# A change to a kernel

A Trainium2 kernel in raw Bass. Each change is traced through the code before it is run; then its result is given, and at the end why.

## The inputs

From the reference program:

~~~python
kernel_name = 'mk_adj_resnorm_d2_adj_r2_8bcbf5'
~~~

The reference program's inputs, by name, type and shape:

~~~text
x: float32 [512, 128]
adj: int32 [512, 512]
L0_gnn_edge_table: float32 [262144, 128]
L0_gnn_w_ih: float32 [384, 128]
L0_gnn_w_hh: float32 [384, 128]
L0_gnn_b_ih: float32 [384]
L0_gnn_b_hh: float32 [384]
L1_gnn_W: float32 [4, 128, 32]
L1_gnn_a: float32 [4, 64, 1]
~~~

## The kernel

This version passes the check below. Parts that the changes do not touch are left out, as marked.

~~~python
from contextlib import ExitStack
import concourse.bass as bass
from concourse import mybir
F32 = mybir.dt.float32
F16 = mybir.dt.float16
BF16 = mybir.dt.bfloat16
U32 = mybir.dt.uint32
I32 = mybir.dt.int32
ALU = mybir.AluOpType
ACT = mybir.ActivationFunctionType
P = 128
EPS = 1e-5
# ... lines 13 to 24 stand in the diff
    _, NH, D = w_gat.shape
    G = 4
    NBUF = 2
    NGROUP = N // G
    AHEAD = 2
    HV = H + NH
    assert H == P and NH * D == H and Q == 4
    with ExitStack() as ctx:
        def sb(name, shape, dt=F32):
            return ctx.enter_context(nc.sbuf_tensor(name, shape, dt))
        def ps(name, shape, dt=F32):
            return ctx.enter_context(nc.psum_tensor(name, shape, dt))
        def sem(name):
            return ctx.enter_context(nc.semaphore(name))
# ... lines 39 to 51 left out
        ident = sb("ident", [P, P])
        ident16 = sb("ident16", [P, P], F16)
        upper16 = sb("upper16", [P, P], F16)
        upto16 = sb("upto16", [P, P], F16)
        step16 = sb("step16", [P, N], F16)
        headmask = sb("headmask", [P, NH])
# ... lines 58 to 70 stand in the diff
        adj16 = sb("adj16", [P, N], F16)
        ones16 = sb("ones16", [P, 1], F16)
        adj_turn = sb("adj_turn", [P, Q - 1, N], F16)
        deg16 = sb("deg16", [P, Q], F16)
# ... lines 75 to 77 left out
        most = sb("most", [P, 1])
        both = sb("both", [P, 2])
# ... lines 80 to 88 stand in the diff
        eprod = sb("eprod", [P, NC, H])
        empty = sb("empty", [P, Q])
        empty16 = sb("empty16", [P, Q], F16)
# ... lines 92 to 113 left out
        eps_col = sb("eps_col", [P, 2])
        spread = sb("spread", [P, Q])
# ... lines 116 to 129 stand in the diff
        y2 = sb("y2", [P, Q, H])
        out_sb = sb("out_sb", [P, Q, H])
        adj_f = sb("adj_f", [P, Q, N])[:]
        negm = sb("negm", [P, Q, N])[:]
        adjT = sb("adjT", [P, Q, N])[:]
# ... lines 135 to 153 left out
        u3 = upper_half(u_parts[:].rearrange("p t n k -> p (t n k)")).rearrange("p (t n k) -> p t n k", t=Q, k=3)
        h3 = upper_half(h_parts[:].rearrange("p s t h -> p (s t h)")).rearrange("p (s t h) -> p s t h", s=3, t=Q)
        wa = wcat[:, H:H + 2 * NH]
        bank = [ps(f"bank{k}", [P, 512])[:] for k in range(8)]
# ... lines 158 to 162 left out
        sel_bank = [bank[2], bank[3]]
# ... lines 164 to 167 left out
        idx_bank = bank[7]
        proj_bank = [bank[5 + g][:, 0:2 * (H + 2 * NH)].rearrange("p (t f) -> p t f", t=2) for g in range(2)]
        z_bank = bank[4]
# ... lines 171 to 215 stand in the diff
        s_idxp = sem("s_idxp"); s_idx = sem("s_idx"); s_edge = [sem(f"s_edge{c}") for c in range(NC)]
        s_xres = sem("s_xres"); s_xlo = sem("s_xlo")
        s_xT = sem("s_xT")
        s_abd = sem("s_abd"); s_wap = sem("s_wap"); s_wa = sem("s_wa")
        s_sq = sem("s_sq"); s_totp = sem("s_totp"); s_flag = sem("s_flag"); s_emp = sem("s_emp"); s_emp16 = sem("s_emp16")
        s_rrp = sem("s_rrp"); s_rr = sem("s_rr"); s_new = sem("s_new")
        s_xg = sem("s_xg"); s_xgc = sem("s_xgc"); s_ep = sem("s_ep"); s_agg = sem("s_agg"); s_aggT = sem("s_aggT")
        s_gr = sem("s_gr"); s_gn = sem("s_gn"); s_gz = sem("s_gz"); s_tr = sem("s_tr"); s_tz = sem("s_tz")
        s_npre = sem("s_npre"); s_tn = sem("s_tn"); s_var = sem("s_var"); s_rstd = sem("s_rstd"); s_x1 = sem("s_x1"); s_yT = sem("s_yT"); s_yp = sem("s_yp"); s_hnp = sem("s_hnp"); s_hn = sem("s_hn"); s_brz = sem("s_brz")
        s_cmp = sem("s_cmp"); s_wcc = sem("s_wcc")
        s_x1Tp = sem("s_x1Tp"); s_x1T = sem("s_x1T"); s_proj = sem("s_proj"); s_u = sem("s_u"); s_u3 = sem("s_u3")
        s_h = sem("s_h"); s_hres = sem("s_hres"); s_hlo = sem("s_hlo")
        s_meanp = sem("s_meanp"); s_eps = sem("s_eps"); s_std = sem("s_std"); s_x1n = sem("s_x1n")
        s_z = sem("s_z"); s_zr = sem("s_zr"); s_zs = sem("s_zs"); s_zT = sem("s_zT"); s_zf = sem("s_zf"); s_zm = sem("s_zm")
        s_mT = sem("s_mT"); s_zd = sem("s_zd"); s_pe = sem("s_pe"); s_hg = sem("s_hg"); s_vals = sem("s_vals")
        s_num = sem("s_num"); s_rcp = sem("s_rcp"); s_hp = sem("s_hp"); s_y = sem("s_y"); s_o = sem("s_o")
        s_dv = sem("s_dv"); s_out = sem("s_out")
        s_T = [sem(f"s_T{b}") for b in range(NBUF)]; s_adjf = sem("s_adjf"); s_adjTp = sem("s_adjTp")
        s_adjT = sem("s_adjT"); s_prod = sem("s_prod"); s_acol = sem("s_acol"); s_dagg = sem("s_dagg")
        s_daggc = sem("s_daggc"); s_wide = sem("s_wide"); s_neg = sem("s_neg"); s_hc = sem("s_hc"); s_v = sem("s_v")
        s_e = sem("s_e"); s_p = sem("s_p"); s_pt = sem("s_pt"); s_ptc = sem("s_ptc"); s_att = sem("s_att")
        s_ri = sem("s_ri"); s_dd = sem("s_dd")
# ... lines 238 to 242 left out
        def _(sp):
# ... lines 244 to 255 left out
            with sp.If(sparse == 0):
# ... lines 257 to 259 left out
                with sp.Fori(0, NGROUP // NBUF - 1) as it:
                    for b in range(NBUF):
                        sp.wait_ge(s_prod, it * NBUF + b + 1)
                        src = T_v[bass.ds((it * NBUF + b + NBUF) * G, G)].rearrange("i p f -> p i f")
                        sp.dma_start(T_buf[:, b], src).then_inc(s_T[b], 16)
# ... lines 265 to 272 left out
        def _(pool):
            pool.wait_ge(s_c0, 4)
            nc.gpsimd.affine_select(out=upper16[:], in_=upper16[:], compare_op=ALU.is_ge, fill=1.0, base=0,
                                    pattern=[[-1, P]], channel_multiplier=1).then_inc(s_ctri, 1)
            nc.gpsimd.affine_select(out=ident16[:], in_=ident16[:], compare_op=ALU.not_equal, fill=1.0, base=0,
                                    pattern=[[-1, P]], channel_multiplier=1).then_inc(s_cid, 1)
            nc.gpsimd.affine_select(out=ident[:], in_=ident[:], compare_op=ALU.not_equal, fill=1.0, base=0,
# ... lines 280 to 288 stand in the diff
                           allow_small_or_imprecise_dtypes=True).then_inc(s_cidx, 1)
            nc.gpsimd.affine_select(out=headmask[:], in_=headmask[:], compare_op=ALU.is_ge, fill=0.0, base=0,
                                    pattern=[[-D, NH]], channel_multiplier=1).then_inc(s_cmask, 1)
            pool.wait_ge(s_rw0, 1)
            nc.gpsimd.iota(row_w[:].rearrange("p (t f) -> p t f", t=Q)[:, :, 0:NH], [[0, Q], [0, NH]], base=1,
                           channel_multiplier=1, allow_small_or_imprecise_dtypes=True).then_inc(s_rw, 1)
            pool.wait_ge(s_cmask, 1)
            nc.gpsimd.affine_select(out=headmask[:], in_=headmask[:], compare_op=ALU.is_ge, fill=0.0, base=D - 1,
                                    pattern=[[D, NH]], channel_multiplier=-1).then_inc(s_head, 1)
# ... lines 298 to 305 left out
            with pool.If(sparse == 0):
                pool.wait_ge(s_adjT, Q)
                with pool.Fori(0, NGROUP // 2) as it:
                    for par in range(2):
                        pool.wait_ge(s_dagg, it * 2 + AHEAD)
                        src = adjT.rearrange("p j (q i) -> p j q i", q=Q)[:, :, :, bass.ds(it * 2 + par, 1)]
                        nc.gpsimd.tensor_copy(acol[:, par].unsqueeze(3), src).then_inc(s_acol, 1)
# ... lines 313 to 315 left out
        def _(act):
            act.dma_start(columns_sb[:], columns).then_inc(s_cols, 16)
            act.wait_ge(s_pad, 1)
            nc.scalar.activation(warm[:, 1:2], warm[:, 0:1], ACT.Tanh)
            def bits(t):
                act.wait_ge(s_adj[t], 16)
                dst, src = (adj16[:], adj_i[:, 0]) if t == 0 else (adj_turn[:, t - 1], adj_t[:, t - 1])
                nc.scalar.activation(dst, src, ACT.Square, accum_out=tot_in[:, 3, t:t + 1]).then_inc(s_bits, 1)
            def keep_degree(t):
                if t > 0:
                    act.wait_ge(s_degp, t)
                    src = degree_bank[:, t:t + 1]
                else:
                    act.wait_ge(s_bits, Q)
                    src = tot_in[:, 3, 0:1]
                nc.scalar.copy(deg16[:, t:t + 1], src).then_inc(s_deg, 1)
# ... lines 332 to 334 left out
                nc.scalar.activation(posm[:, t], rank_banks[t % 2], ACT.Identity, bias=tot_in[:, 1, t:t + 1]).then_inc(s_posT, 1)
            def sums(t):
# ... lines 337 to 343 stand in the diff
            bits(2)
            keep_degree(2)
            positions(1)
            bits(3)
            keep_degree(3)
            positions(2)
# ... lines 350 to 355 stand in the diff
            nc.scalar.activation(a_bd[:, 1], headmask[:], ACT.Copy, scale=a_col[:, 1:2]).then_inc(s_abd, 1)
            sums(0)
# ... lines 358 to 360 left out
                .then_inc(s_hn, 1)
            sums(2)
# ... lines 363 to 369 stand in the diff
            act.wait_ge(s_brz, 1)
            def gates(g):
                ts = slice(2 * g, 2 * g + 2)
# ... lines 373 to 392 left out
            def keep_x1T():
                act.wait_ge(s_x1Tp, 1)
                nc.scalar.copy(x1T, tiles4[3]).then_inc(s_x1T, 1)
            act.wait_ge(s_flag, 1)
            sparse = act.value_load(flag[0:1, 0:1], min_val=0, max_val=1)
            with act.If(sparse == 1):
                def keep_agg(g):
                    act.wait_ge(s_agg, g + 1)
                    nc.scalar.copy(aggT[:, 2 * g:2 * g + 2].rearrange("h t p -> h (t p)"), bank[6][:, 0:2 * P])\
                        .then_inc(s_aggT, 1)
                keep_xr(2)
                keep_agg(0)
# ... lines 405 to 411 stand in the diff
                scaled_h(0, h_parts[:, 0], s_h)
                gates(1)
                ready(ACT.Sqrt, 2)
                deviation(1)
# ... lines 416 to 422 stand in the diff
                for j in range(Q):
                    act.wait_ge(s_adjTp, j + 1)
                    nc.scalar.copy(adjT[:, j], bank[4 + j % 2]).then_inc(s_adjT, 1)
                nc.scalar.copy(aggT[:, Q - 1, P - 1:P], ident[:, 0:1]).then_inc(s_daggc, AHEAD)
                with act.Fori(0, NGROUP // 2) as it:
                    for par in range(2):
                        act.wait_ge(s_dagg, it * 2 + par + 1 + AHEAD)
                        dst = aggT[:, :, bass.ds(it * 2 + par, 1)]
                        nc.scalar.copy(dst, bank[6 + par][:, 0:G].unsqueeze(2)).then_inc(s_daggc, 1)
# ... lines 432 to 444 left out
        def _(pe):
            def base(t):
# ... lines 447 to 462 left out
            def ranks(t):
# ... lines 464 to 466 left out
                for k in range(Q):
                    mm = nc.tensor.matmul(rank_banks[t % 2][:, k * P:N], adj_turn[:, t - 1, k * P:(k + 1) * P], step16[:, 0:N - k * P],
# ... lines 469 to 478 stand in the diff
                    else:
# ... lines 480 to 491 stand in the diff
                done = sum(len(cs) for cs in IDX[:e + 1])
                pe.wait_ge(s_col, done)
                if e > 0:
                    pe.wait_ge(s_idx, e)
                for c in IDX[e]:
# ... lines 497 to 513 stand in the diff
                else:
                    pe.wait_ge(s_xgc, k - 1)
                for jb in range(Q):
                    for s in range(3):
                        nc.tensor.matmul(x_bank[k % 2][:, i * P:(i + 1) * P], cols_at(jb, c), x3[:, s, jb],
# ... lines 519 to 527 stand in the diff
                for c in XGROUP[k]:
                    source_rows(c)
                target_rows(k)
            def hidden(k, at, ts):
                pe.wait_ge(s_deg, Q - 1)
                pe.wait_ge(s_xT, 16)
                pe.wait_ge(s_whh, 16)
                cols = slice(ts.start * P, ts.stop * P)
                return nc.tensor.matmul(at[:, cols], whhT[:, k], xT[:, ts.start:ts.stop].rearrange("h t p -> h (t p)"),
                                        start=(ts.start == 0), stop=(k == 2), skip_group_check=True)
            def gates(g):
# ... lines 539 to 543 left out
                pe.wait_ge(s_col, NC)
# ... lines 545 to 566 left out
            pe.wait_ge(s_ones, 2)
# ... lines 568 to 570 left out
            pe.wait_ge(s_cid, 2)
# ... lines 572 to 574 left out
            base(1)
            pe.wait_ge(s_step, 2)
            ranks(1)
            select(0)
            select(1)
# ... lines 580 to 586 stand in the diff
            index(1)
            degrees(3)
# ... lines 589 to 618 stand in the diff
            pe.wait_ge(s_abd, 1)
            pe.wait_ge(s_col, NC)
# ... lines 621 to 631 left out
            pe.wait_ge(s_ones, 3)
# ... lines 633 to 638 left out
            with pe.If(sparse == 1):
                def aggregate(g):
                    if g == 0:
                        pe.wait_ge(s_flag, 1)
# ... lines 643 to 658 stand in the diff
                source_rows(4)
                pe.wait_ge(s_aggT, 1)
                gates(0)
# ... lines 662 to 668 stand in the diff
                aggregate(1)
                pe.wait_ge(s_aggT, 2)
# ... lines 671 to 673 left out
                def edge_logits(g):
                    pe.wait_ge(s_u3, g + 1)
                    if g == 0:
                        pe.wait_ge(s_xgc, len(XGROUP))
                    for c in range(NC):
                        at = z_at(c)
                        for jb in range(2 * g, 2 * g + 2):
                            mm = nc.tensor.matmul(at, cols_at(jb, c), u3[:, jb, 0:NH].rearrange("p n k -> p (n k)"),
                                                  start=(g == 0 and c == 0 and jb == 0), stop=False, skip_group_check=True)
# ... lines 683 to 692 stand in the diff
                def gather_h(g, s, chunks):
                    for c in chunks:
                        for jb in range(2 * g, 2 * g + 2):
                            mm = nc.tensor.matmul(hg_at(c), cols_at(jb, c), h3[:, s, jb],
                                                  start=(g == 0 and s == 0 and c % 4 == 0 and jb == 0), stop=False,
                                                  skip_group_check=True)
                    return mm
                def add_mean(g):
                    for t in range(2 * g, 2 * g + 2):
                        for s in range(3):
                            mm = nc.tensor.matmul(mean_bank, part512[:], h3[:, s, t], start=(t == 0 and s == 0),
                                                  stop=(t == Q - 1 and s == 2), skip_group_check=True)
# ... lines 705 to 715 stand in the diff
                pe.wait_ge(s_tz, 2)
# ... lines 717 to 770 stand in the diff
                for j in range(Q):
                    if j >= 2:
                        pe.wait_ge(s_adjT, j - 1)
                    for q in range(Q):
                        src = adj_f[:, q].rearrange("p (s j) -> p j s", j=Q)[:, j]
# ... lines 776 to 820 left out
        def _(dve):
            chain = [0]
            def link(ins):
                chain[0] += 1
                ins.then_inc(s_dv, 1)
                dve.wait_ge(s_dv, chain[0])
            nc.vector.memset(upper16[:], 0.0).then_inc(s_c0, 1)
            nc.vector.memset(ident16[:], 0.0).then_inc(s_c0, 1)
            nc.vector.memset(ident[:], 0.0).then_inc(s_c0, 1)
            nc.vector.memset(headmask[:], 1.0).then_inc(s_c0, 1)
            nc.vector.memset(warm[:], 0.0).then_inc(s_pad, 1)
            nc.vector.memset(row_w[:], 0.0).then_inc(s_rw0, 1)
            nc.vector.memset(ones16[:], 1.0).then_inc(s_one, 1)
            nc.vector.memset(ones_f[:], 1.0).then_inc(s_ones, 1)
            nc.vector.memset(ones_adj[:], 1.0).then_inc(s_ones, 1)
            nc.vector.memset(part128[:], 1.0 / P).then_inc(s_ones, 1)
            nc.vector.memset(step16[:, P:N], 1.0).then_inc(s_step, 1)
# ... lines 838 to 842 left out
            nc.vector.memset(margin[:, :, 2:3], -0.75)
# ... lines 844 to 858 stand in the diff
            dve.wait_ge(s_ones, 3)
            def keep_base(t):
                dve.wait_ge(s_base, t + 1)
                nc.vector.tensor_tensor(tot_in[:, 0:3, t], base_bank, margin[:, min(t, 1)], ALU.add).then_inc(s_basec, 1)
# ... lines 863 to 866 left out
            def row_onehot(t):
# ... lines 868 to 879 stand in the diff
                                        want.unsqueeze(1).broadcast_to([P, Q, P]), ALU.is_equal).then_inc(s_col, 1)
            def edge_index(e):
# ... lines 882 to 888 stand in the diff
                if k == 1:
                    dve.wait_ge(s_x, 16)
                    nc.vector.tensor_tensor(x_parts[:, 1], x_il, x3[:, 0], ALU.subtract).then_inc(s_xres, 1)
                else:
                    dve.wait_ge(s_xres, 1)
                    nc.vector.tensor_tensor(x_parts[:, 2], x_parts[:, 1], x3[:, 1], ALU.subtract).then_inc(s_xlo, 1)
            dve.wait_ge(s_adj[0], 16)
            nc.vector.tensor_tensor_scan(prefix[:], ones_adj[:], adj_i[:, 0], 0.0, ALU.mult, ALU.add).then_inc(s_scan, 1)
# ... lines 897 to 908 left out
            dve.wait_ge(s_toff, Q)
# ... lines 910 to 912 left out
            col_onehot(2)
            edge_index(1)
# ... lines 915 to 935 stand in the diff
            dve.wait_ge(s_totp, 1)
            link(nc.vector.tensor_copy(totals[:], bank[6][:, 0:2 * Q]))
            nc.vector.tensor_reduce(most[:], totals[:, 0:Q], AX, ALU.max)
            link(nc.vector.tensor_reduce(both[:], totals[:].rearrange("p (k t) -> p k t", k=2), AX, ALU.add))
            link(nc.vector.tensor_tensor(same[:], both[:, 0:1], both[:, 1:2], ALU.is_equal))
            nc.vector.scalar_tensor_tensor(flag[:], most[:], float(CAP), same[:], ALU.is_le, ALU.mult).then_inc(s_flag, 1)
# ... lines 942 to 949 stand in the diff
                ts = slice(2 * g, 2 * g + 2)
                dve.wait_ge(s_tr, g + 1)
                dve.wait_ge(s_hn, 1)
                link(nc.vector.scalar_tensor_tensor(g_t[:, ts], g_r[:, ts], 1.0, hn_sb[:, ts], ALU.add, ALU.mult))
# ... lines 954 to 956 left out
            def mixed(g, link):
# ... lines 958 to 962 left out
                nc.vector.tensor_tensor(yT[:, ts], g_t2[:, ts], g_t[:, ts], ALU.subtract).then_inc(s_yT, 1)
# ... lines 964 to 967 left out
            def moments(g, link):
# ... lines 969 to 974 left out
                if g == 0:
                    link(ins)
                    nc.vector.tensor_scalar(epsv[:, 0:2], mv[:, 0:2, 1], 4 * EPS, None, ALU.add).then_inc(s_var, 1)
# ... lines 978 to 999 left out
            def finish():
# ... lines 1001 to 1005 left out
                for n in range(Q):
                    nc.vector.tensor_scalar(out_sb[:, n], y2[:, n], mv[:, n, 0:1], rstd[:, n:n + 1],
                                            ALU.subtract, ALU.mult).then_inc(s_o, 1)
# ... lines 1009 to 1011 left out
            with dve.If(sparse == 1):
                def product(k):
                    c = ORDER[k]
                    dve.wait_ge(s_xgc, group_of(c) + 1)
                    dve.wait_ge(s_edge[c], 16)
                    nc.vector.tensor_tensor(eprod[:, c], edge[:, c], xg_at(c), ALU.mult).then_inc(s_ep, 1)
# ... lines 1018 to 1023 left out
                def split_h(g):
                    ts = slice(2 * g, 2 * g + 2)
                    dve.wait_ge(s_h, g + 1)
                    nc.vector.tensor_tensor(h_parts[:, 1, ts], h_parts[:, 0, ts], h3[:, 0, ts], ALU.subtract).then_inc(s_hres, 1)
                    dve.wait_ge(s_hres, g + 1)
                    nc.vector.tensor_tensor(h_parts[:, 2, ts], h_parts[:, 1, ts], h3[:, 1, ts], ALU.subtract).then_inc(s_hlo, 1)
                for k in range(5):
                    product(k)
                gated(0)
                product(5)
                product(6)
# ... lines 1035 to 1041 stand in the diff
                split_h(0)
                gated(1)
                normalise(0)
                mixed(1, link)
                moments(1, link)
                keep_u(1)
                split_u(1)
                split_h(1)
# ... lines 1050 to 1075 stand in the diff
                                            (bank[0], bank[7], bank[1])[b][:, 0:n * P]
                                            .rearrange("p (c n d) -> p c n d", c=n, n=NH),
                                            vals[:, cs, H:HV].unsqueeze(3).broadcast_to([P, n, NH, D]), ALU.mult)\
                        .then_inc(s_vals, 1)
                def reciprocals(k):
                    dve.wait_ge(s_num, k + 1)
# ... lines 1082 to 1090 left out
                for q in range(Q):
                    own = x1n[:].rearrange("p n (q d) -> p n q d", q=Q)[:, :, q]
                    ins = nc.vector.scalar_tensor_tensor(own, mean_bank.rearrange("p (n d) -> p n d", n=NH), empty[:, q:q + 1],
# ... lines 1094 to 1104 left out
            with dve.Else():
# ... lines 1106 to 1127 left out
                with dve.Fori(0, Q) as t:
                    at = [0]
# ... lines 1130 to 1135 left out
                    for n in range(NH):
                        ins = nc.vector.tensor_tensor(vm[:, n], bank[n],
# ... lines 1138 to 1162 left out
def kernel(**inputs):
# ... lines 1164 to 1170 left out
    N, H = x.shape
    Q = N // P
    NH, _, D = w_gat.shape
# ... lines 1174 to 1198 left out
~~~

## The check

Each version is built for the chip and then run in the instruction-level simulator with its race detector on. The run must end, and the outputs must be finite and agree with the reference within bounds. A version can fail by a data race, a semaphore race, a deadlock, NaN or inf, wrong values, a read of memory that it has not written, or a refusal by the build. The simulator fills memory that was never written with NaN and refuses most reads of bytes that still belong to an earlier tile.

## Change 1, to the kernel above

~~~diff
--- before.py
+++ after.py
@@ -13,12 +13,13 @@
 SLOPE = 0.2
 NEG = -1e30
 AX = mybir.AxisListType.X
-CAP = 320
-NC = 10
-ORDER = (0, 1, 2, 3, 8, 4, 5, 6, 7, 9)
-IDX = ((0,), (1,), (2, 3), (8,), (4, 5), (6, 7), (9,))
-XGROUP = ((0, 1), (2, 3), (8,), (4, 5), (6, 7), (9,))
-PAIRW = 2 * CAP + 64
+CAP = 288
+TAIL = CAP - 2 * P
+NC = 9
+MIX = 8
+ORDER = (0, 1, 2, 8, 3, 4, 5, 6, 7)
+IDX = ((0,), (1,), (2, 3), (4, 5), (6, 7), (8,))
+XGROUP = ((0, 1), (2, 3), (8,), (4, 5), (6, 7))
 def build_gnn(nc, x, x_turned, adj, adj_first, adj_turned, edge_table, w_hh, w_ih, w_gat, w_gat_turned, columns, out):
     N, H = x.shape
     Q = N // P
@@ -58,13 +59,12 @@
         ones_f = sb("ones_f", [P, P])
         ones_adj = sb("ones_adj", [P, N], F16)
         slot_mid = sb("slot_mid", [P, CAP], F16)
-        slot_mix = sb("slot_mix", [P, 2, 64], F16)
+        slot_mix = sb("slot_mix", [P, Q, TAIL], F16)
         slot0 = sb("slot0", [P, CAP], F16)
         jcol = sb("jcol", [P, Q], F16)
         icol = sb("icol", [P, 1], BF16)
-        VS = 3 * P
-        V0 = 64
-        tile_off = sb("tile_off", [P, 2])
+        fold = sb("fold", [P, TAIL])
+        tile_off = sb("tile_off", [P, 1])
         row_w = sb("row_w", [P, Q * 20], F16)
         warm = sb("warm", [1, 8])
         prefix = sb("prefix", [P, N], F16)
@@ -80,9 +80,10 @@
         same = sb("same", [P, 1])
         flag = sb("flag", [P, 1], I32)
         held = sb("held", [P, 2, CAP], F16)
-        rowhot = sb("rowhot", [P, 2 * PAIRW], F16)
+        rowhot = sb("rowhot", [P, Q, CAP], F16)
+        mix_rows = sb("mix_rows", [P, P], F16)
         posm = sb("posm", [P, Q, N], F16)
-        colhot = sb("colhot", [P, Q, Q * CAP], F16)
+        colhot = sb("colhot", [P, Q, NC * P], F16)
         eidx = sb("eidx", [P, NC], U32)
         edge = sb("edge", [P, NC, H])
         xr = sb("xr", [P, len(XGROUP), 4, P])
@@ -116,14 +117,14 @@
         u_parts = sb("u_parts", [P, Q, 2 * NH, 3])
         u_sb = u_parts[:, :, :, 0]
         h_parts = sb("h_parts", [P, 3, Q, H])
-        rrow = sb("rrow", [16, VS + 2])
-        newrow = sb("newrow", [16, VS + 1])
+        rrow = sb("rrow", [16, CAP + 2])
+        newrow = sb("newrow", [16, CAP + 1])
         z_sb = sb("z_sb", [P, NC, NH])
-        z_all = sb("z_all", [P, NC * NH])
-        zs = sb("zs", [P, 2, 2, NH])
-        zmax_f = sb("zmax_f", [16, VS])
-        zmax = sb("zmax", [16, VS])
-        zd = sb("zd", [P, NC, NH])
+        z_all = sb("z_all", [P, 2 * 5 * NH])
+        zs = sb("zs", [P, Q, NH])
+        zmax_f = sb("zmax_f", [16, CAP])
+        zmax = sb("zmax", [16, CAP])
+        zd = sb("zd", [P, 2 * 5, NH])
         vals = sb("vals", [P, NC, HV])
         dinv = sb("dinv", [P, Q, NH])
         hp = sb("hp", [P, Q, H])
@@ -171,45 +172,36 @@
         zT_bank = bank[2][0:16, :]
         mean_bank = bank[5][:, 0:H]
         num_bank = [bank[k][:, 0:2 * HV].rearrange("p (t f) -> p t f", t=2) for k in (2, 3)]
-        def tile_at(t):
-            return (t // 2) * PAIRW + (0, CAP + 64)[t % 2]
         def rows_of(t):
-            return rowhot[:, tile_at(t):tile_at(t) + CAP]
+            return rowhot[:, t]
         def rows_at(c):
-            first = tile_at(c // 2) + (0, P, 64, P + 64)[c % 4]
-            return rowhot[:, first:first + P]
+            return rowhot[:, c // 2, (c % 2) * P:(c % 2 + 1) * P]
         def tail_rows(t):
-            first = tile_at(t) + (2 * P, -64)[t % 2]
-            return rowhot[:, first:first + P]
-        def tail_slots(t):
-            first = tile_at(t) + (2 * P, 0)[t % 2]
-            return rowhot[:, first:first + 64]
+            return rowhot[:, t, 2 * P:CAP]
+        def part(t):
+            return slice(t * TAIL, (t + 1) * TAIL)
         def slots_of(c):
-            if c < 8:
-                first = (c // 4) * 2 * CAP + (0, 1, 3, 4)[c % 4] * P
-            else:
-                first = (c - 8) * 2 * CAP + 2 * P
-            return slice(first, first + P)
+            return slice(c * P, (c + 1) * P)
         def cols_at(jb, c):
             return colhot[:, jb, slots_of(c)]
         def z_at(c):
-            k = (c % 2) * 4 + c // 2 if c < 8 else c
+            k = (c % 2) * 5 + c // 2
             return z_bank[:, k * 3 * NH:(k + 1) * 3 * NH]
         def group_of(c):
             return [c in cs for cs in XGROUP].index(True)
         def xg_at(c):
             k = group_of(c)
             return xr[:, k, XGROUP[k].index(c)]
-        def rT_at(c, t):
+        def rT_at(c):
             k = group_of(c)
-            return xr[:, k, 2 + XGROUP[k].index(c) if c < 8 else 1 + t % 2]
+            return xr[:, k, len(XGROUP[k]) + XGROUP[k].index(c)]
         def hg_at(c):
             return (bank[0], bank[1], bank[7])[c // 4][:, (c % 4) * P:(c % 4 + 1) * P]
         s_x = sem("s_x"); s_adj = [sem(f"s_adj{q}") for q in range(Q)]; s_whh = sem("s_whh"); s_wih = sem("s_wih"); s_wg = sem("s_wg"); s_adjd = sem("s_adjd")
         s_cols = sem("s_cols"); s_one = sem("s_one")
         s_c0 = sem("s_c0"); s_cmask = sem("s_cmask"); s_cid = sem("s_cid"); s_ctri = sem("s_ctri"); s_slotc = sem("s_slotc")
         s_cidx = sem("s_cidx"); s_rw0 = sem("s_rw0"); s_rw = sem("s_rw"); s_head = sem("s_head"); s_tw = sem("s_tw")
-        s_ones = sem("s_ones"); s_gap = sem("s_gap"); s_toff = sem("s_toff"); s_pad = sem("s_pad")
+        s_ones = sem("s_ones"); s_fold = sem("s_fold"); s_zl = sem("s_zl"); s_mix = sem("s_mix"); s_toff = sem("s_toff"); s_pad = sem("s_pad")
         s_scan = sem("s_scan"); s_base = sem("s_base"); s_basec = sem("s_basec"); s_held = sem("s_held"); s_bits = sem("s_bits"); s_deg = sem("s_deg")
         s_degp = sem("s_degp"); s_rank = sem("s_rank"); s_posT = sem("s_posT"); s_step = sem("s_step"); s_mid = sem("s_mid"); s_sum = sem("s_sum")
         s_pos = sem("s_pos"); s_row = sem("s_row"); s_sel = sem("s_sel"); s_col = sem("s_col")
@@ -280,9 +272,8 @@
                                     pattern=[[-1, P]], channel_multiplier=1).then_inc(s_cid, 1)
             nc.gpsimd.iota(slot0[:], [[1, CAP]], base=0, channel_multiplier=0,
                            allow_small_or_imprecise_dtypes=True).then_inc(s_slotc, 1)
-            for hf in range(2):
-                nc.gpsimd.iota(slot_mix[:, hf], [[1, 64]], base=(2 * P, 0)[hf], channel_multiplier=0,
-                               allow_small_or_imprecise_dtypes=True).then_inc(s_slotc, 1)
+            nc.gpsimd.iota(slot_mix[:], [[0, Q], [1, TAIL]], base=2 * P, channel_multiplier=0,
+                           allow_small_or_imprecise_dtypes=True).then_inc(s_slotc, 1)
             nc.gpsimd.iota(jcol[:], [[1, Q]], base=0, channel_multiplier=Q,
                            allow_small_or_imprecise_dtypes=True).then_inc(s_cidx, 1)
             nc.gpsimd.iota(icol[:], [[0, 1]], base=0, channel_multiplier=Q * N,
@@ -337,7 +328,7 @@
                 nc.scalar.activation(negm[:, t], adj_i[:, 0] if t == 0 else adj_t[:, t - 1], ACT.Copy, accum_out=tot_in[:, 4, t:t + 1]).then_inc(s_sum, 1)
             def keep_xr(k):
                 act.wait_ge(s_xg, k + 1)
-                n = 4 * P if len(XGROUP[k]) == 2 else 3 * P
+                n = 2 * len(XGROUP[k]) * P
                 nc.scalar.copy(xr[:, k].rearrange("p f h -> p (f h)")[:, 0:n], x_bank[k % 2][:, 0:n]).then_inc(s_xgc, 1)
             bits(1)
             keep_degree(1)
@@ -350,6 +341,8 @@
             positions(3)
             bits(0)
             keep_degree(0)
+            act.wait_ge(s_row, Q)
+            nc.scalar.copy(mix_rows[:].rearrange("p (t s) -> p t s", t=Q), rowhot[:, :, 2 * P:CAP]).then_inc(s_mix, 1)
             act.wait_ge(s_cols, 16)
             act.wait_ge(s_head, 1)
             nc.scalar.activation(a_bd[:, 0], headmask[:], ACT.Copy, scale=a_col[:, 0:1])
@@ -363,7 +356,7 @@
             sums(3)
             keep_xr(0)
             act.wait_ge(s_rrp, 1)
-            nc.scalar.copy(rrow[:, 1:VS + 1], bank[7][0:16, 0:VS]).then_inc(s_rr, 1)
+            nc.scalar.copy(rrow[:, 1:CAP + 1], bank[7][0:16, 0:CAP]).then_inc(s_rr, 1)
             act.wait_ge(s_wap, 1)
             nc.scalar.copy(wa, bank[3][:, 0:2 * NH]).then_inc(s_wa, 1)
             keep_xr(1)
@@ -405,7 +398,6 @@
                 gates(0)
                 keep_xr(3)
                 keep_xr(4)
-                keep_xr(5)
                 act.wait_ge(s_emp, 1)
                 nc.scalar.copy(empty16[:], empty[:]).then_inc(s_emp16, 1)
                 keep_agg(1)
@@ -416,7 +408,7 @@
                 scaled_h(1, h_parts[:, 0], s_h)
                 ready(ACT.Exp, 3)
                 act.wait_ge(s_zd, 1)
-                nc.scalar.activation(vals[:, :, H:HV], zd[:], ACT.Exp).then_inc(s_pe, 1)
+                nc.scalar.activation(vals[:, :, H:HV], zd[:, 0:NC], ACT.Exp).then_inc(s_pe, 1)
                 ready(ACT.Sqrt, 4)
                 deviation(2)
             with act.Else():
@@ -469,10 +461,10 @@
                                           start=(k == 0), stop=(k == Q - 1), skip_group_check=True)
                 mm.then_inc(s_rank, 1)
             def select(k):
-                c = ORDER[k]
+                c = k
                 if k >= 2:
                     pe.wait_ge(s_col, k - 1)
-                tiles = (c // 2,) if c < 8 else (2 * (c - 8), 2 * (c - 8) + 1)
+                tiles = (c // 2,) if c < MIX else range(Q)
                 for t in tiles:
                     if t == 0:
                         pe.wait_ge(s_pos, 1)
@@ -480,12 +472,12 @@
                         pe.wait_ge(s_posT, t)
                     pe.wait_ge(s_row, t + 1)
                     for jb in range(Q):
-                        if c < 8:
+                        if c < MIX:
                             at = sel_bank[k % 2][:, jb * P:(jb + 1) * P]
                             src = rows_at(c)
                         else:
-                            at = sel_bank[k % 2][:, jb * P + (t % 2) * 64:jb * P + (t % 2) * 64 + 64]
-                            src = tail_slots(t)
+                            at = sel_bank[k % 2][:, jb * P + t * TAIL:jb * P + (t + 1) * TAIL]
+                            src = tail_rows(t)
                         mm = nc.tensor.matmul(at, posm[:, t, jb::Q], src, start=True, stop=True)
                 mm.then_inc(s_sel, 1)
             def index(e):
@@ -497,17 +489,15 @@
                     for jb in range(Q):
                         nc.tensor.matmul(idx_bank[:, c:c + 1], cols_at(jb, c), jcol[:, jb:jb + 1],
                                          start=(jb == 0), stop=False)
-                    if c < 8:
-                        mm = nc.tensor.matmul(idx_bank[:, c:c + 1], rows_at(c), icol[:], start=False, stop=True)
-                    else:
-                        nc.tensor.matmul(idx_bank[:, c:c + 1], tail_rows(2 * (c - 8)), icol[:], start=False, stop=False)
-                        mm = nc.tensor.matmul(idx_bank[:, c:c + 1], tail_rows(2 * (c - 8) + 1), icol[:],
-                                              start=False, stop=True)
+                    if c == MIX:
+                        pe.wait_ge(s_mix, 1)
+                    rows = rows_at(c) if c < MIX else mix_rows[:]
+                    mm = nc.tensor.matmul(idx_bank[:, c:c + 1], rows, icol[:], start=False, stop=True)
                 mm.then_inc(s_idxp, 1)
             def source_rows(c):
                 k = group_of(c)
                 i = XGROUP[k].index(c)
-                pe.wait_ge(s_col, ORDER.index(c) + 1)
+                pe.wait_ge(s_col, c + 1)
                 pe.wait_ge(s_xlo, 1)
                 if k < 2:
                     pe.wait_ge(s_posT, Q - 1)
@@ -519,9 +509,11 @@
                                          start=(jb == 0 and s == 0), stop=(jb == Q - 1 and s == 2))
             def target_rows(k):
                 cs = XGROUP[k]
-                for i in range(2):
+                for i in range(len(cs)):
                     at = (len(cs) + i) * P
-                    src = rows_at(cs[i]) if len(cs) == 2 else tail_rows(2 * (cs[0] - 8) + i)
+                    if cs[i] == MIX:
+                        pe.wait_ge(s_mix, 1)
+                    src = rows_at(cs[i]) if cs[i] < MIX else mix_rows[:]
                     mm = nc.tensor.matmul(x_bank[k % 2][:, at:at + P], src, ident16[:], start=True, stop=True)
                 mm.then_inc(s_xg, 1)
             def source_features(k):
@@ -580,7 +572,6 @@
             degrees(2)
             ranks(2)
             pe.wait_ge(s_cidx, 2)
-            pe.wait_ge(s_gap, 2)
             base(2)
             index(0)
             select(2)
@@ -589,30 +580,27 @@
             select(3)
             ranks(3)
             base(3)
+            hidden(2, bank[1], range(0, 1))
             select(4)
-            hidden(2, bank[1], range(0, 1))
+            hidden(2, bank[1], range(1, 2))
             index(2)
-            hidden(2, bank[1], range(1, 2))
             select(5)
             hidden(2, bank[1], range(2, 3))
             select(6)
             hidden(2, bank[1], range(3, 4)).then_inc(s_hnp, 1)
             index(3)
             select(7)
+            source_rows(0)
+            select(8)
             index(4)
-            select(8)
-            source_rows(0)
-            select(9)
-            index(5)
             source_rows(1)
             target_rows(0)
-            index(6)
+            index(5)
             source_rows(2)
             pe.wait_ge(s_idx, len(IDX))
             pe.wait_ge(s_rw, 1)
             for t in range(Q):
-                first = 64 * (1 - t % 2)
-                mm = nc.tensor.matmul(bank[7][0:16, first:first + CAP], row_w[:, 16 * t:16 * t + 16], rows_of(t),
+                mm = nc.tensor.matmul(bank[7][0:16, 0:CAP], row_w[:, 16 * t:16 * t + 16], rows_of(t),
                                       start=(t == 0), stop=(t == Q - 1), skip_group_check=True)
             mm.then_inc(s_rrp, 1)
             pe.wait_ge(s_wg, 32)
@@ -643,16 +631,11 @@
                     else:
                         pe.wait_ge(s_aggT, 1)
                     first = True
-                    for c in ORDER[5 * g:5 * g + 5]:
+                    for c, t in ((4 * g, 0), (4 * g + 1, 0), (4 * g + 2, 1), (MIX, 0), (4 * g + 3, 1), (MIX, 1)):
                         pe.wait_ge(s_ep, ORDER.index(c) + 1)
-                        if c < 8:
-                            t = (c // 2) % 2
-                            mm = nc.tensor.matmul(bank[6][:, t * P:(t + 1) * P], eprod[:, c], rT_at(c, t), start=first,
-                                                  stop=False, skip_group_check=True)
-                        else:
-                            both_rT = xr[:, group_of(c), 1:3].rearrange("s t p -> s (t p)")
-                            mm = nc.tensor.matmul(bank[6][:, 0:2 * P], eprod[:, c], both_rT, start=False, stop=False,
-                                                  skip_group_check=True)
+                        slots = slice(0, P) if c < MIX else part(2 * g + t)
+                        mm = nc.tensor.matmul(bank[6][:, t * P:(t + 1) * P], eprod[slots, c], rT_at(c)[slots], start=first,
+                                              stop=False, skip_group_check=True)
                         first = False
                     mm.then_inc(s_agg, 1)
                 aggregate(0)
@@ -662,7 +645,6 @@
                 source_rows(5)
                 target_rows(3)
                 source_features(4)
-                source_features(5)
                 raw_x1(0)
                 pe.wait_ge(s_xgc, len(XGROUP))
                 project(0)
@@ -683,10 +665,10 @@
                         if 4 * g <= c < 4 * g + 4:
                             mm = nc.tensor.matmul(at, rows_at(c), u3[:, c // 2, NH:2 * NH].rearrange("p n k -> p (n k)"),
                                                   start=False, stop=False, skip_group_check=True)
-                        if c == 8 + g:
-                            for hf in range(2):
-                                mm = nc.tensor.matmul(at, tail_rows(2 * g + hf),
-                                                      u3[:, 2 * g + hf, NH:2 * NH].rearrange("p n k -> p (n k)"),
+                        if c == MIX:
+                            for t in range(2 * g, 2 * g + 2):
+                                mm = nc.tensor.matmul(at[part(t)], tail_rows(t),
+                                                      u3[:, t, NH:2 * NH].rearrange("p n k -> p (n k)"),
                                                       start=False, stop=False, skip_group_check=True)
                     if g == 1:
                         mm.then_inc(s_z, 1)
@@ -705,11 +687,11 @@
                     return mm
                 pe.wait_ge(s_h, 1)
                 pe.wait_ge(s_rr, 1)
-                gather_h(0, 0, (8, 9))
+                gather_h(0, 0, (8,))
                 pe.wait_ge(s_tr, 2)
                 gather_h(0, 0, range(4))
                 pe.wait_ge(s_hres, 1)
-                gather_h(0, 1, (8, 9, 0, 1, 2, 3))
+                gather_h(0, 1, (8, 0, 1, 2, 3))
                 edge_logits(0)
                 raw_x1(1)
                 project(1)
@@ -717,54 +699,56 @@
                 gather_h(0, 0, range(4, 8))
                 gather_h(0, 1, range(4, 8))
                 pe.wait_ge(s_hlo, 1)
-                gather_h(0, 2, (8, 9, 0, 1, 2, 3))
+                gather_h(0, 2, (8, 0, 1, 2, 3))
                 edge_logits(1)
                 gather_h(0, 2, range(4, 8))
                 add_mean(0)
                 pe.wait_ge(s_npre, 2)
+                pe.wait_ge(s_zl, 1)
+                for k in range(2):
+                    nc.tensor.transpose(zT_bank[:, k * P:(k + 1) * P], z_all[:, 20 * k:20 * k + 16], ident[:])
+                pe.wait_ge(s_fold, 1)
                 pe.wait_ge(s_zs, 1)
-                for k in range(2):
-                    nc.tensor.transpose(zT_bank[:, (1 + k) * P:(2 + k) * P], z_all[:, 16 * k:16 * k + 16], ident[:])
-                for k in (0, 3):
-                    mm = nc.tensor.transpose(zT_bank[:, k * P:(k + 1) * P], zs[:].rearrange("p g k n -> p (g k n)"), ident[:])
-                mm.then_inc(s_zT, 1)
+                nc.tensor.matmul(zT_bank[:, 2 * P:CAP], zs[:].rearrange("p t n -> p (t n)"), fold[:], start=True, stop=True)\
+                    .then_inc(s_zT, 1)
                 pe.wait_ge(s_h, 2)
                 gather_h(1, 0, range(NC))
                 pe.wait_ge(s_hres, 2)
-                gather_h(1, 1, (0, 1, 2, 3, 8, 9))
+                gather_h(1, 1, (0, 1, 2, 3, 8))
                 pe.wait_ge(s_zm, 1)
                 for k in range(2):
-                    nc.tensor.transpose(z_bank[:, 16 * k:16 * k + 16], zmax[:, 64 + k * P:64 + (k + 1) * P], ident[0:16, 0:16])
-                for hf in range(2):
-                    at = (2 * P + 64, 0)[hf]
-                    own = ident[0:16, 0:16].rearrange("r (g k n) -> r g k n", g=2, k=2)[:, :, hf]
-                    mm = nc.tensor.matmul(z_bank[64 * hf:64 * hf + 64, 32:40], zmax[:, at:at + 64], own,
+                    nc.tensor.transpose(z_bank[:, 20 * k:20 * k + 16], zmax[:, k * P:(k + 1) * P], ident[0:16, 0:16])
+                for t in range(Q):
+                    mm = nc.tensor.matmul(z_bank[part(t), 16:20], zmax[:, 2 * P:CAP], ident[0:16, NH * t:NH * t + NH],
                                           start=True, stop=True)
                 mm.then_inc(s_mT, 1)
                 gather_h(1, 1, range(4, 8))
                 pe.wait_ge(s_hlo, 2)
-                for chunks in (range(4), (8, 9), range(4, 8)):
+                for chunks in (range(4), (8,), range(4, 8)):
                     gather_h(1, 2, chunks).then_inc(s_hg, 1)
                 add_mean(1).then_inc(s_meanp, 1)
                 def scatter(c, t):
-                    return nc.tensor.matmul(num_bank[t // 2][:, t % 2], rT_at(c, t), vals[:, c],
+                    slots = slice(0, P) if c < MIX else part(t)
+                    return nc.tensor.matmul(num_bank[t // 2][:, t % 2], rT_at(c)[slots], vals[slots, c],
                                             start=False, stop=False, skip_group_check=True)
                 pe.wait_ge(s_emp16, 1)
                 for t in range(Q):
                     nc.tensor.matmul(num_bank[t // 2][:, t % 2, H:HV], ident16[:], empty16[:, t:t + 1].broadcast_to([P, NH]),
                                      start=(t % 2 == 0), stop=False, skip_group_check=True)
                 pe.wait_ge(s_vals, 1)
-                for c in range(4):
+                for c in range(3):
                     scatter(c, c // 2)
                 pe.wait_ge(s_vals, 2)
-                scatter(8, 0)
-                scatter(8, 1).then_inc(s_num, 1)
-                scatter(9, 2)
-                scatter(9, 3)
+                scatter(MIX, 0)
+                scatter(3, 1)
+                scatter(MIX, 1).then_inc(s_num, 1)
+                scatter(MIX, 2)
                 pe.wait_ge(s_vals, 3)
-                for c in range(4, 8):
-                    mm = scatter(c, c // 2)
-                mm.then_inc(s_num, 1)
+                scatter(4, 2)
+                scatter(5, 2)
+                scatter(6, 3)
+                scatter(MIX, 3)
+                scatter(7, 3).then_inc(s_num, 1)
             with pe.Else():
                 pe.wait_ge(s_adjf, 1)
                 pe.wait_ge(s_xgc, 2)
@@ -844,15 +828,13 @@
             nc.vector.memset(margin[:, 0, 1:2], -0.5)
             nc.vector.memset(margin[:, 1, 1:2], 0.0)
             nc.vector.memset(rrow[:, 0:1], -1.0)
-            nc.vector.memset(rrow[:, VS + 1:VS + 2], -1.0)
-            for g in range(2):
-                nc.vector.memset(rowhot[:, g * PAIRW + CAP:g * PAIRW + CAP + 64], 0.0).then_inc(s_gap, 1)
+            nc.vector.memset(rrow[:, CAP + 1:CAP + 2], -1.0)
+            nc.vector.memset(z_all[:, 36:40], 0.0)
             for t in range(Q):
-                part = slice(64 * (t % 2), 64 * (t % 2) + 64)
-                nc.vector.memset(tile_off[part, t // 2:t // 2 + 1], float(N * t)).then_inc(s_toff, 1)
+                nc.vector.memset(tile_off[part(t)], float(N * t)).then_inc(s_toff, 1)
             dve.wait_ge(s_cid, 2)
             nc.vector.tensor_tensor(upto16[:], upper16[:], ident16[:], ALU.add).then_inc(s_tw, 1)
-            dve.wait_ge(s_slotc, 3)
+            dve.wait_ge(s_slotc, 2)
             nc.vector.tensor_scalar(slot_mid[:], slot0[:], 0.5, None, ALU.add).then_inc(s_mid, 1)
             nc.vector.tensor_scalar(slot_mix[:], slot_mix[:], 0.5, None, ALU.add).then_inc(s_mid, 1)
             nc.vector.scalar_tensor_tensor(step16[:, 0:P], ident16[:], 0.5, upper16[:], ALU.mult, ALU.add).then_inc(s_step, 1)
@@ -868,12 +850,11 @@
                 dve.wait_ge(s_held, t + 1)
                 nc.vector.tensor_tensor(rows_of(t), held[:, t % 2], slot0[:], ALU.is_equal).then_inc(s_row, 1)
             def col_onehot(k):
-                c = ORDER[k]
+                c = k
                 dve.wait_ge(s_sel, k + 1)
                 src = sel_bank[k % 2]
-                if c < 8:
-                    at = slots_of(c).start - (c // 2) * CAP
-                    want = slot_mid[:, at:at + P]
+                if c < MIX:
+                    want = slot_mid[:, (c % 2) * P:(c % 2 + 1) * P]
                 else:
                     want = slot_mix[:].rearrange("p a s -> p (a s)")
                 nc.vector.tensor_tensor(colhot[:, :, slots_of(c)], src.rearrange("p (j s) -> p j s", j=Q),
@@ -882,7 +863,7 @@
                 dve.wait_ge(s_idxp, e + 1)
                 c = IDX[e][0]
                 n = len(IDX[e])
-                off = float(N * (c // 2)) if c < 8 else tile_off[:, c - 8:c - 7]
+                off = float(N * (c // 2)) if c < MIX else tile_off[:]
                 nc.vector.tensor_scalar(eidx[:, c:c + n], idx_bank[:, c:c + n], off, float(N * N - 1), ALU.add, ALU.min)\
                     .then_inc(s_idx, 1)
             def split_x(k):
@@ -915,21 +896,19 @@
             row_onehot(2)
             split_x(1)
             col_onehot(3)
-            col_onehot(4)
             keep_base(3)
             held_slots(3)
             edge_index(2)
             row_onehot(3)
+            col_onehot(4)
             col_onehot(5)
+            split_x(2)
+            edge_index(3)
             col_onehot(6)
-            edge_index(3)
-            split_x(2)
             col_onehot(7)
             edge_index(4)
             col_onehot(8)
-            col_onehot(9)
             edge_index(5)
-            edge_index(6)
             dve.wait_ge(s_cols, 16)
             link(nc.vector.tensor_tensor(bias_rz[:], bias_i[:, 0:2], bias_h[:, 0:2], ALU.add))
             nc.vector.tensor_scalar(bias_rz[:], bias_rz[:], 0.5, None, ALU.mult).then_inc(s_brz, 1)
@@ -942,8 +921,10 @@
             dve.wait_ge(s_deg, Q)
             nc.vector.tensor_scalar(empty[:], deg16[:], 0.0, None, ALU.is_equal).then_inc(s_emp, 1)
             dve.wait_ge(s_rr, 1)
-            link(nc.vector.tensor_tensor(newrow[:], rrow[:, 1:VS + 2], rrow[:, 0:VS + 1], ALU.not_equal))
+            link(nc.vector.tensor_tensor(newrow[:], rrow[:, 1:CAP + 2], rrow[:, 0:CAP + 1], ALU.not_equal))
             nc.vector.tensor_scalar(newrow[:], newrow[:], NEG, None, ALU.mult).then_inc(s_new, 1)
+            dve.wait_ge(s_cid, 2)
+            nc.vector.tensor_reduce(fold[:], ident[:].rearrange("p (t s) -> p s t", t=Q), AX, ALU.add).then_inc(s_fold, 1)
             dve.wait_ge(s_cmp, 1)
             nc.vector.tensor_tensor(wcc[:], wcat[:], bank[3][:, 0:H + 2 * NH], ALU.subtract).then_inc(s_wcc, 1)
             def gated(g):
@@ -1035,7 +1016,6 @@
                 mixed(0, link)
                 product(7)
                 product(8)
-                product(9)
                 moments(0, link)
                 keep_u(0)
                 split_u(0)
@@ -1050,26 +1030,26 @@
                 dve.wait_ge(s_z, 1)
                 link(nc.vector.tensor_reduce(z_sb[:], z_bank[:, 0:NC * 3 * NH].rearrange("p (c n k) -> p c n k", c=NC, n=NH),
                                              AX, ALU.add))
-                link(nc.vector.scalar_tensor_tensor(z_all[:], z_sb[:].rearrange("p c n -> p (c n)"), SLOPE,
-                                                    z_sb[:].rearrange("p c n -> p (c n)"), ALU.mult, ALU.max))
-                shared = z_all[:, 8 * NH:NC * NH].rearrange("p (g n) -> p g n", g=2)
-                nc.vector.tensor_copy(zs[:], shared.unsqueeze(2).broadcast_to([P, 2, 2, NH])).then_inc(s_zs, 1)
+                nc.vector.scalar_tensor_tensor(z_all[:, 0:NC * NH], z_sb[:].rearrange("p c n -> p (c n)"), SLOPE,
+                                               z_sb[:].rearrange("p c n -> p (c n)"), ALU.mult, ALU.max).then_inc(s_zl, 1)
+                dve.wait_ge(s_zl, 1)
+                dve.wait_ge(s_head, 1)
+                nc.vector.tensor_tensor(zs[:], z_all[:, 16:20].unsqueeze(1).broadcast_to([P, Q, NH]),
+                                        headmask[:].unsqueeze(2).broadcast_to([P, Q, NH]), ALU.mult).then_inc(s_zs, 1)
                 normalise(1)
                 dve.wait_ge(s_new, 1)
                 dve.wait_ge(s_zT, 1)
-                nc.vector.tensor_tensor_scan(zmax_f[:], newrow[:, 0:VS], zT_bank[:, V0:V0 + VS], 0.0, ALU.add, ALU.max)\
+                nc.vector.tensor_tensor_scan(zmax_f[:], newrow[:, 0:CAP], zT_bank[:, 0:CAP], 0.0, ALU.add, ALU.max)\
                     .then_inc(s_zf, 1)
                 dve.wait_ge(s_zf, 1)
-                nc.vector.tensor_tensor_scan(zmax[:, ::-1], newrow[:, VS:0:-1], zmax_f[:, ::-1], 0.0, ALU.add, ALU.max)\
+                nc.vector.tensor_tensor_scan(zmax[:, ::-1], newrow[:, CAP:0:-1], zmax_f[:, ::-1], 0.0, ALU.add, ALU.max)\
                     .then_inc(s_zm, 1)
                 dve.wait_ge(s_mT, 1)
-                nc.vector.tensor_tensor(zd[:, 0:8].rearrange("p (t k) n -> p k t n", k=2),
-                                        z_all[:, 0:8 * NH].rearrange("p (k t n) -> p k t n", k=2, t=Q),
-                                        z_bank[:, 0:32].rearrange("p (k t n) -> p k t n", k=2, t=Q), ALU.subtract)
-                nc.vector.tensor_tensor(zd[:, 8:NC].rearrange("p g n -> p (g n)"), z_all[:, 8 * NH:NC * NH], z_bank[:, 32:40],
-                                        ALU.subtract).then_inc(s_zd, 1)
+                nc.vector.tensor_tensor(zd[:].rearrange("p (t k) n -> p k t n", k=2),
+                                        z_all[:].rearrange("p (k t n) -> p k t n", k=2, t=5),
+                                        z_bank[:, 0:40].rearrange("p (k t n) -> p k t n", k=2, t=5), ALU.subtract).then_inc(s_zd, 1)
                 dve.wait_ge(s_pe, 1)
-                for b, cs in enumerate((slice(0, 4), slice(8, 10), slice(4, 8))):
+                for b, cs in enumerate((slice(0, 4), slice(8, 9), slice(4, 8))):
                     dve.wait_ge(s_hg, b + 1)
                     n = cs.stop - cs.start
                     nc.vector.tensor_tensor(vals[:, cs, 0:H].rearrange("p c (n d) -> p c n d", n=NH),
~~~

### Trace

1. Hunks in order.
- Constants: CAP 288, TAIL 32, NC 9, MIX 8; new ORDER, IDX (6 groups), XGROUP (5).
- Buffers: `slot_mix`, `fold`, `tile_off`, `rowhot`, `mix_rows`, `colhot`, `rrow`, `newrow`, `z_all`, `zs`, `zmax`, `zd`.
- Helpers: `rows_of`, `rows_at`, `tail_rows`, `part`, `slots_of`, `z_at`, `rT_at`. Semaphores: `s_gap` out; `s_fold`, `s_zl`, `s_mix` in.
- Pool: one iota for `slot_mix`.
- ACT: `keep_xr` size, `mix_rows` copy, `rrow` width, `keep_xr(5)` dropped, Exp on `zd[:, 0:NC]`.
- PE: select, index, target_rows, issue order, row-id matmul in bank 7, aggregate, logits in bank 4, gathers in banks 0/1/7, zT in bank 2, mT in bank 4, scatter in banks 2/3.
- DVE: memsets, `col_onehot`, `edge_index`, order, `fold`, nine products, softmax.

2. Geometry. TAIL = 288-256 = 32, so `part(t)` is one quadrant: 0, 32, 64, 96. `colhot` holds 9*128 columns per jb, and `slots_of(8)` ends at 1152. For chunk 8, select writes `jb * P + t * TAIL`, at most 3*128+128 = 512, one bank. Each of those matmuls has start and stop, so clearing neighbours' bits costs nothing, because data stays. `slot_mix` is 256..287 plus 0.5, four times; fp16 spacing there is 0.25, so it is exact. Pool now posts two `s_slotc` increments and DVE waits for 2. The `s_gap` wait and both its increments disappear together.

3. Does the reordered PE/DVE/ACT chain lock? Select(k) waits `s_col` k-1.
- select(4): `s_col` 3, `s_posT` 2, `s_row` 3; col_onehot(2) and row_onehot(2) come earlier on DVE.
- index(2): done = 4, so `s_col` 4, and `s_idx` 2. DVE does col_onehot(3) before edge_index(2), and edge_index(1) earlier.
- select(5): `s_col` 4, `s_row` 3. select(6): `s_col` 5, `s_row` 4, `s_posT` 3; row_onehot(3) follows edge_index(2), which needs index(2), already issued.
- index(3): done = 6, col_onehot(5), `s_idx` 3. select(7): `s_col` 6.
- source_rows(0): `s_xlo`, supplied by split_x(2) right after col_onehot(5).
- select(8): `s_col` 7; col_onehot(6) follows edge_index(3), whose index(3) is already issued.
- index(4): done = 8, col_onehot(7), `s_idx` 4. index(5): done = 9, col_onehot(8), `s_idx` 5, and `s_mix`.
The chain advances at every step.

4. Can the ACT wait `act.wait_ge(s_row, Q)` block something row 4 needs? Row 4 needs index(2), select(4), base(3) and `s_deg` 3. ACT's keep_degree(3) and positions(1..3) all stand before the new wait. No cycle appears. The copy views `mix_rows` as [P,4,32] from `rowhot[:, :, 2 * P:CAP]`, the same shape, and both readers on PE wait `s_mix`.

5. Does the earlier `hidden(2, bank[1], range(0, 1))` hit a live bank 1? It used to follow select(4) for chunk 8, which waited `s_col` 3, `s_posT` 1 and `s_row` 2. Full bank maps are left out. Its own wait for `s_deg` 3 stands, and the move takes only the guard up to col_onehot(2), which reads bank 2. No printed reader of bank 1 depended on that.

6. Edge index for chunk 8: four column matmuls, then `mix_rows` with `icol`, one accumulation group. `tile_off` holds 512*t on quadrant t, four memsets, and `s_toff` is awaited at Q. The row-id matmul starts after `s_idx` reaches 6, so bank 7 has been read. Its 288 columns fit `rrow[:, 1:CAP + 1]`; sentinels sit at 0 and 289; `newrow` has 289 entries, and the scans take 0..287 and 288..1.

7. Feature groups. Group 2 has one chunk: source in slot 0, target in slot 1; keep_xr(2) copies 256 columns; `rT_at(8)` is slot 1. Pair groups copy 512 and use 2 and 3. Group 3 comes from source_rows(4), (5), target_rows(3). source_features(4) is last, so `s_xgc` reaches 5, which is len(XGROUP). Products: ORDER index 3 is chunk 8 in group 2 (`s_xgc` 3), index 4 is chunk 3. Five come before gated(0), then 5, 6, 7, 8: nine increments, the number aggregate(1) needs for chunk 7.

8. Aggregate uses K = 32 operands: `eprod[slots, c]` and `rT_at(c)[slots]`, both fp32 and starting on one quadrant. The Trainium skill (TensorE: Matmul & The Clock Gate) allows row positions 0, 32, 64, 96. Do two row tiles meet in bank 6? The PSUM page warns that different row tiles writing one bank collide. The order is MIX t=0, then chunk 3 with all 128 rows, then MIX t=1. The full-row matmul lies between them, and aggregate(1) repeats this with quadrants 2 and 3 after `s_aggT`. Whether full-row and 32-row neighbours of different modes count as a collision is not settled there; they share row group and the measured case is two tiles of one mode.

9. Scatter has the same shape: MIX 0, chunk 3, MIX 1 into bank 2; MIX 2 into bank 3 follows directly, but in another bank; 4, 5, 6, MIX 3, 7 into bank 3. Every tile gets its two chunks and its tail. The first `s_num` sits after tiles 0 and 1 are complete and the second after chunk 7. `s_vals` 1, 2, 3 cover 0-3, 8, 4-7, matching the DVE slices (4, 1, 4 chunks). The bits of columns are cleared by the t = 0 and t = 2 `empty16` matmuls, so first scatters overwrite and later ones add.

10. Logits. `z_at` gives k = 0..4 for chunks 0, 2, 4, 6, 8 and 5..8 for 1, 3, 5, 7: 108 columns. Tail matmuls write `at[part(t)]`, M = 32, after the jb matmuls have set the bits of those columns. Different column tiles may share a bank. `z_all[:, 16:20]` is therefore chunk 8.

11. Fold. `headmask[p, t]` is 1 for p in quadrant t, so `zs` keeps `z_all` there. `fold[p, s]` is the sum of ident over t, 1 when p % 32 == s. The product gives row (t n), column s = z of slot 32t+s: exactly tile t's tail. `fold` is written by DVE after `s_cid` 2, and PE waits `s_fold`, `s_zs` and `s_zl`. Transposes read columns 0:16 and 20:36 of `z_all`, all written.

12. Return path. Transposes put maxima in bank 4 columns 0:16 and 20:36; `ident[0:16, 4t:4t+4]` selects rows for columns 16:20 of quadrant t. Columns 36:40 still hold old logits, and `z_all[:, 36:40]` was zeroed, so the unused `zd[:, 9]` is finite. That memset is followed by many DVE link waits before the read. `zd` index 2t+k equals the chunk. Exp reads nine of ten.

13. Gathers: chunk 8 starts bank 7 after `s_rr`; each (g, s) covers 0-7 and 8 once. `s_hg` reaches 3 in the order of banks 0, 7, 1. If more than 288 edges fall in a tile, `flag` selects the dense path, whose printed waits do not depend on removed names.

14. No fault is found. Riskiest is the 32-row matmul at partition 96 and the row-tile pairs in one bank; the alternating order `(MIX, 0), (4 * g + 3, 1), (MIX, 1)` keeps the tiles apart. A build refusal or a bank conflict there is the remaining doubt. The forecast is a pass.

Verdict before the run: it passes the check (chance of passing: 71 in 100).

### Result

The version failed with a data race.

~~~text
PsumBankConflict: PSUM bank conflict (core 0): PE WRITE(bank6) and the earlier PE WRITE(bank6) both use PSUM bank 6, partitions 0-31, and nothing orders them: the earlier instruction is PE instruction #215 and engine PE is only synchronized with PE instructions through #209. PSUM collision: two Tensor Engine matmuls from different row tiles (stationary operands at SBUF partitions 0 and 32, tiling mode 32x128) write the same PSUM bank quadrant (partitions 0-127 and 0-127) without ordering. The PE array runs different row tiles of one tiling mode concurrently; on trn2 this is NRT error 1004 (PSUM_COLLISION) at 4 or more fp32 columns per matmul and silently wrong sums at 1-2 columns.
Prior Instruction I-757 :  PE Matmult wait:S[s_ep]>=4 out=[dt.float32@bank6_set:[[512, 128], [1, 128]]] in=[dt.float32@xr_set+1152:[[2560, 32], [1, 128]], dt.float32@eprod_set+1024:[[1152, 32], [1, 128]]] start_tensor_calc=False stop_tensor_calc=False tile_size=(32, 128) tile_position=(0, 0) 
Current Instruction I-761 :  PE Matmult wait:S[s_ep]>=4 out=[dt.float32@bank6_set+128:[[512, 128], [1, 128]]] in=[dt.float32@xr_set+83072:[[2560, 32], [1, 128]], dt.float32@eprod_set+37888:[[1152, 32], [1, 128]]] start_tensor_calc=False stop_tensor_calc=False tile_size=(32, 128) tile_position=(32, 0)  update:S[s_agg]++1
~~~

## Trying a fix

Both quoted instructions are tail products of chunk 8 in `aggregate(0)`. I-757 reads SBUF partitions 0-31 and writes `bank6` columns 0-127; I-761 (the #215 comparison's current instruction) reads partitions 32-63 and writes columns 128-255. `eprod[slots, c]` with `part(2 * g + t)` made them two row tiles of mode 32x128. PE is synchronized with itself only through #209, and step 8's full-row matmul for chunk 3 supplies no completion wait. A repair can make the second tail product wait for the first one's completion. A semaphore does so without another bank or changed sums. `aggregate(1)` repeats the slip at partitions 64 and 96. `scatter` repeats it in bank 2 (`MIX` 0 and 1) and in bank 3 (`MIX` 2 and 3), so all four pairs are ordered.

~~~diff
--- before.py
+++ after.py
@@ -203,4 +203,5 @@
         s_cidx = sem("s_cidx"); s_rw0 = sem("s_rw0"); s_rw = sem("s_rw"); s_head = sem("s_head"); s_tw = sem("s_tw")
         s_ones = sem("s_ones"); s_fold = sem("s_fold"); s_zl = sem("s_zl"); s_mix = sem("s_mix"); s_toff = sem("s_toff"); s_pad = sem("s_pad")
+        s_tail = sem("s_tail")
         s_scan = sem("s_scan"); s_base = sem("s_base"); s_basec = sem("s_basec"); s_held = sem("s_held"); s_bits = sem("s_bits"); s_deg = sem("s_deg")
         s_degp = sem("s_degp"); s_rank = sem("s_rank"); s_posT = sem("s_posT"); s_step = sem("s_step"); s_mid = sem("s_mid"); s_sum = sem("s_sum")
@@ -635,6 +636,10 @@
                         pe.wait_ge(s_ep, ORDER.index(c) + 1)
                         slots = slice(0, P) if c < MIX else part(2 * g + t)
+                        if c == MIX and t == 1:
+                            pe.wait_ge(s_tail, g + 1)
                         mm = nc.tensor.matmul(bank[6][:, t * P:(t + 1) * P], eprod[slots, c], rT_at(c)[slots], start=first,
                                               stop=False, skip_group_check=True)
+                        if c == MIX and t == 0:
+                            mm.then_inc(s_tail, 1)
                         first = False
                     mm.then_inc(s_agg, 1)
@@ -740,12 +745,14 @@
                     scatter(c, c // 2)
                 pe.wait_ge(s_vals, 2)
-                scatter(MIX, 0)
+                scatter(MIX, 0).then_inc(s_tail, 1)
                 scatter(3, 1)
+                pe.wait_ge(s_tail, 3)
                 scatter(MIX, 1).then_inc(s_num, 1)
-                scatter(MIX, 2)
+                scatter(MIX, 2).then_inc(s_tail, 1)
                 pe.wait_ge(s_vals, 3)
                 scatter(4, 2)
                 scatter(5, 2)
                 scatter(6, 3)
+                pe.wait_ge(s_tail, 4)
                 scatter(MIX, 3)
                 scatter(7, 3).then_inc(s_num, 1)
~~~

Each first tail product now raises `s_tail` on completion, and its partner waits for counts 1, 2, 3 and 4 in turn. Each increment precedes its wait on PE, and later increments follow earlier waits, so neither deadlock nor a semaphore race should arise. One semaphore is added. The main risk is a fault in the softmax or scatter stage that the first stop hid; step 8 and step 9 order the full-row neighbours only by the queue, yet the message did not name one. Chance of passing: 80 in 100.

The patched version passed the check.

The pass bears out the race and the counts of `s_tail`. It does not show that `scatter` needed its waits, since no run tested them alone, and the patched version was not run on a chip. The patch cures the fault. In the message, #215 is the number of the earlier instruction, I-757.

## Why change 1 failed

The deciding rule is that matmuls from different row tiles of one tiling mode must not write the same quadrant of one PSUM bank at the same time, and that software has to order them. It comes from the Trainium skill's page "PSUM — Partial Sum Buffer", which quotes the tiling guide.

Before the change no row tiles arose here: chunks 8 and 9 went through `both_rT` and through `scatter` with all 128 rows as operands.

The PSUM page reports error 1004 for this on trn2 at 4 or more columns. An overlap on a chip across the full-row matmul was not run.

The trace in hindsight. Step 8 reached the exact place and asked "Do two row tiles meet in bank 6?". It then let "The full-row matmul lies between them" stand as separation. It called "not settled" only whether full-row and 32-row neighbours of different modes collide, which is not the pair that failed. Its remark that the measured case is two tiles of one mode was no escape, since both MIX matmuls are of one mode. The full-row matmul issued in between was not accepted as order here, and the `s_ep` waits there concern DVE products.

Step 9 repeated the error for `scatter`: "Scatter has the same shape" was the cue to look for the same missing wait in banks 2 and 3. The failure message names neither pair; the patched version guards both with `s_tail` 3 and 4. Step 9's "first scatters overwrite" is also too broad, though harmless: the `empty16` matmuls write columns H:HV and set their bits, so in those columns the first scatters add.

Step 14 kept a bank conflict as a doubt, yet wrote that the alternating order "keeps the tiles apart" and forecast a pass.

To carry over. When a change puts matmuls on different row tiles of one tiling mode, as 32-row operands at different start partitions do, list every pair that writes the same quadrant of one PSUM bank and require that a semaphore wait, direct or through another engine, or an explicit drain orders the second after the first one's completion; a full-row matmul issued between them was not accepted as order here.
